# A change to a kernel

A Trainium2 kernel in raw Bass for eight cores. Each change is traced through the code before it is run; then its result is given, and at the end why.

## The inputs

The reference program's inputs, by name, type and shape, before any split over the cores:

~~~text
x: float32 [32, 256, 256]
ctx_1024: float32 [32, 256, 256]
itok_BxS2_4_31999: int32 [32, 256]
ctxb_2048x64: float32 [32, 256, 64]
L0_xattn_A: float32 [64, 64]
L0_xattn_Bmat: float32 [256, 64]
L0_xattn_Cmat: float32 [64, 256]
L0_xattn_W_in: float32 [256, 256]
L0_xattn_b_in: float32 [256]
L0_xattn_W_qkv: float32 [768, 256]
L0_xattn_b_qkv: float32 [768]
L0_xattn_W_o: float32 [256, 256]
L0_xattn_b_o: float32 [256]
L0_xattn_W_prog: float32 [256, 64]
L0_xattn_b_prog: float32 [256]
L0_xattn_g1: float32 [256]
L0_xattn_beta1: float32 [256]
L0_xattn_g2: float32 [256]
L0_xattn_beta2: float32 [256]
~~~

## The kernel

This version passes the check below. Parts that the changes do not touch are left out, as marked.

~~~python
from contextlib import ExitStack
import concourse.bass as bass
from concourse import mybir
F32 = mybir.dt.float32
F32R = mybir.dt.float32r
ALU = mybir.AluOpType
ACT = mybir.ActivationFunctionType
AX = mybir.AxisListType
P = 128
EPS = 1e-5
CORES = 8
def xattn_seq_kernel(nc, x, ctx_in, probs, wkvT, wqT, vectors, pack, rows, wprog, out):
    B, T, H = x.shape
    PR = probs.shape[2]
    S = PR
    HD = 32
    NH = H // HD
    NG = H // P
    NJ = P // HD
    NC = T // P
    SCALE = float(HD) ** -0.5
    TO = P // B
    NK = T // TO
    HV = HD + 1
    NS = 3
    assert TO == 32 and 2 * S == P and pack.shape[1] == 2 * NG * H + NG * S + H + S
    stack = ExitStack()
    with stack:
        def sb(name, shape, dt=F32):
            return stack.enter_context(nc.sbuf_tensor(name, shape, dt))
        def sem(name):
            return stack.enter_context(nc.semaphore(name))
        def sems(name, n):
            return [sem(f"{name}{i}") for i in range(n)]
        ident = sb("ident", [P, P])
        ones = sb("ones", [P, P])
        ones_r = sb("ones_r", [P, P], F32R)
# ... lines 38 to 45 left out
        wprogT = sb("wprogT", [PR, H])
        prob_in = sb("prob_in", [P, B, NC * PR])
        prob_meanT = sb("prob_meanT", [PR, B, TO])
        wu_raw = sb("wu_raw", [P, NG, S])
# ... lines 50 to 57 left out
        aT2 = packed[:, 2 * NG * H + NG * S + H:]
        g1, beta1, bq, bk, bv, g2, beta2, b_in = [vecs[:, i] for i in range(8)]
        x_in = sb("x_in", [P, B, NC, H])
        c_in = sb("c_in", [P, B, NC, H])
        stat1 = sb("stat1", [P, B, 4, 6])
        mv1 = sb("mv1", [P, B, 4, 2])
        rstd1 = sb("rstd1", [P, B, 4])
        xnT = [sb(f"xnT{i}", [P, NG, T]) for i in range(2)]
        cnT = [sb(f"cnT{i}", [P, NG, T]) for i in range(2)]
        qT = [sb(f"qT{i}", [P, NG, T]) for i in range(B)]
        kT = [sb(f"kT{i}", [P, NG, T]) for i in range(B)]
        v_aug = sb("v_aug", [P, B, NC, NH, HV])
        neg_max = sb("neg_max", [P, NG, NC, P])
        neg_maxT = [sb(f"neg_maxT{i}", [P, NG, T], F32R) for i in range(2)]
        probs_exp = [sb(f"probs_exp{i}", [P, NH, NC, T]) for i in range(B)]
        first_max = sb("first_max", [P, NG])
        first_bias = sb("first_bias", [P, NG])
        first_rows = sb("first_rows", [P, NG, T])
        first_probs = sb("first_probs", [P, NG, NC, P])
        resid = sb("resid", [P, NK, H])
        rinv = sb("rinv", [P, NH])
        o_sb = sb("o_sb", [P, NH, HD])
        oT_first = sb("oT_first", [P, NG, P])
        oT = sb("oT", [P, NG, P])
        stat2 = sb("stat2", [P, 6])
        mv2 = sb("mv2", [P, 2])
        nmean2 = sb("nmean2", [P, 1])
        rstd2 = sb("rstd2", [P, 1])
        xn2 = sb("xn2", [P, H])
        xn2T = sb("xn2T", [P, NG, P])
        out_sb = sb("out_sb", [P, 2, H])
        yu = sb("yu", [P, NK, B, TO])
        unit = [stack.enter_context(nc.psum_tensor(f"unit{i}", [P, 4, T], F32)) for i in range(NS)]
        bank = [stack.enter_context(nc.psum_tensor(f"bank{i}", [P, 2, T], F32)) for i in range(2)]
        flat0 = bank[0][:].rearrange("p a b -> p (a b)")
        values_v = flat0[:, 0:NH * HV].rearrange("p (h d) -> p h d", d=HV)
        u_bank = bank[1][S:P, 1, 0:P]
        turn_bank = bank[1][:, 0, :].rearrange("p (g t) -> p g t", g=NG)
        y_bank = [bank[1][:, 1, :]] + [unit[2][:, 2, :]] * (NK - 1)
        z_bank = unit[0][0:S, 0, 0:B]
        out_bank = [unit[1][:, 2 * i, :] for i in range(2)]
        clock_bank = unit[2][P - HD:P, 0:2].rearrange("p a b -> p (a b)")
        consts_pool = sem("consts_pool")
        consts_dve = sem("consts_dve")
        ones_done = sem("ones_done")
        v_ones = sem("v_ones")
        c_loaded = sems("c_loaded", B)
        x_loaded = sems("x_loaded", B)
        vecs_in = sem("vecs_in")
        wkv_in = sem("wkv_in")
        wq_in = sem("wq_in")
        pack_in = sem("pack_in")
        rows_in = sem("rows_in")
        progs_in = sem("progs_in")
        resid_in = sem("resid_in")
        resid_pre = sem("resid_pre")
        c_stat = sems("c_stat", B)
        x_stat = sems("x_stat", B)
        c_moments = sems("c_moments", B)
        x_moments = sems("x_moments", B)
        c_rstd = sems("c_rstd", B)
        x_rstd = sems("x_rstd", B)
        c_normed = sems("c_normed", B)
        x_normed = sems("x_normed", B)
        cT_psum = sem("cT_psum")
        xT_psum = sem("xT_psum")
        k_psum = sem("k_psum")
        q_psum = sem("q_psum")
        v_psum = sem("v_psum")
        turned_psum = sem("turned_psum")
        setup_psum = sem("setup_psum")
        cT_done = sem("cT_done")
        xT_done = sem("xT_done")
        k_done = sem("k_done")
        q_done = sem("q_done")
        v_done = sem("v_done")
        turned_done = sem("turned_done")
        setup_done = sem("setup_done")
        score_psum = sems("score_psum", 2)
        max_done = sem("max_done")
        logit_psum = sems("logit_psum", 2)
        exp_done = sem("exp_done")
        first_psum = sem("first_psum")
# ... lines 141 to 168 left out
        out_done = sem("out_done")
        stored = sems("stored", 2)
        z_ready = sem("z_ready")
        y_ready = sem("y_ready")
        def wait(eng, s, value):
            if value > 0:
                eng.wait_ge(s, value)
# ... lines 176 to 178 left out
        def unit_number(what, s, g, u):
            return 2 * pairs.index((what, s, g)) + u
        def unit_of(what, s, g, u):
            return unit[unit_number(what, s, g, u) % NS]
        singles = [("context", 0), ("x", 0), ("keys", 0), ("queries", 0), ("values", 0), ("context", 1), ("keys", 1), ("x", 1),
                   ("turned", 0), ("queries", 1), ("context", 2), ("values", 1), ("turned", 1), ("x", 2), ("keys", 2),
                   ("context", 3), ("queries", 2), ("turned", 2), ("values", 2), ("x", 3), ("keys", 3), ("turned", 3),
                   ("queries", 3), ("values", 3), ("turned", 4), ("first", 3), ("setup", 0), ("turned", 5),
                   ("first values", 0), ("firstT", 3), ("turned", 6), ("setup", 1), ("turned", 7), ("setup", 2)]
        def bank_number(what, n):
            if (what, n) == ("setup", 2):
                return 1
            return singles.index((what, n)) % 2
        def bank_of(what, n):
            return bank[bank_number(what, n)]
        def bank_before(what, n):
            i = singles.index((what, n))
            same = [one for one in singles[:i] if bank_number(*one) == bank_number(what, n)]
            return same[-1] if same else None
        def single_read(what, n):
            return {"context": (cT_done, n + 1), "x": (xT_done, n + 1), "keys": (k_done, n + 1), "queries": (q_done, n + 1),
                    "values": (v_done, n + 1), "turned": (turned_done, n + 1), "setup": (setup_done, n + 1),
                    "first": (first_exp, 1), "firstT": (firstT_done, 1),
                    "first values": (o_done, 1)}[what]
        last_parts = [(slice(0, H // 2), out_bank[(NK - 1) % 2][:, 0:H // 2]), (slice(H // 2, H), turn_bank[:, 0])]
        block = stack.enter_context(nc.Block())
        @block.sync
        def _(sp):
            def load_c(b):
                sp.dma_start(c_in[:, b], ctx_in[b].rearrange("(c p) h -> p c h", p=P)).then_inc(c_loaded[b], 16)
            def load_x(b):
                sp.dma_start(x_in[:, b], x[b].rearrange("(c p) h -> p c h", p=P)).then_inc(x_loaded[b], 16)
            load_c(0)
            sp.dma_start(vecs[:], vectors).then_inc(vecs_in, 16)
            sp.dma_start(wkv[:], wkvT).then_inc(wkv_in, 16)
            for b in range(1, B):
                load_c(b)
                load_x(b)
            sp.dma_start(packed[:], pack).then_inc(pack_in, 16)
            sp.dma_start(prob_in[:], probs.rearrange("b (p c) s -> p b (c s)", p=P)).then_inc(progs_in, 16)
            sp.dma_start(wprogT[:], wprog).then_inc(progs_in, 16)
            sp.dma_start(row_in[:], rows.unsqueeze(0).broadcast_to([P, 2, H])).then_inc(rows_in, 16)
            for b in range(B):
                sp.dma_start(resid[TO * b:TO * b + TO], x[b].rearrange("(k t) h -> t k h", t=TO)).then_inc(resid_in, 16)
            for k in range(NK):
                sp.wait_ge(out_done, k + 1 + (k == NK - 1))
                sp.dma_start(out[:, TO * k:TO * k + TO], out_sb[:, k % 2]).then_inc(stored[k % 2], 16)
            for n in range(2):
                sp.wait_ge(stored[n], 16 * (NK // 2))
        @block.gpsimd
        def _(pool):
            pool.memset(ident[:], 0.0).then_inc(consts_pool, 1)
            pool.wait_ge(consts_pool, 1)
            pool.affine_select(out=ident[:], in_=ident[:], compare_op=ALU.not_equal, fill=1.0, base=0,
                               pattern=[[-1, P]], channel_multiplier=1).then_inc(consts_pool, 1)
            pool.memset(neg_max[:], 0.0).then_inc(consts_pool, 1)
            pool.wait_ge(consts_dve, 1)
            def deviations(b, first, moments, done):
                pool.wait_ge(moments, 1)
                pool.tensor_tensor(rstd1[:, b, first:first + 2], rstd1[:, b, first:first + 2], minus_half[:], ALU.pow)\
                    .then_inc(done, 1)
            def normalise(src, b, first, rstd, done):
                pool.wait_ge(rstd, 1)
                for c in range(NC):
                    m = first + c
                    last = pool.tensor_scalar(src[:, b, c], src[:, b, c], mv1[:, b, m, 0:1], rstd1[:, b, m:m + 1],
                                              ALU.subtract, ALU.mult)
                last.then_inc(done, 1)
            for b in range(B):
                deviations(b, 2, c_moments[b], c_rstd[b])
                if b == 0:
                    deviations(b, 0, x_moments[b], x_rstd[b])
                if b:
                    normalise(c_in, b, 2, c_rstd[b], c_normed[b])
                    deviations(b, 0, x_moments[b], x_rstd[b])
                    normalise(x_in, b, 0, x_rstd[b], x_normed[b])
            pool.wait_ge(setup_done, 2)
            pool.wait_ge(resid_in, 16 * B)
            for first, last in ((0, 1), (1, NK)):
                pool.tensor_tensor(resid[:, first:last], resid[:, first:last],
                                   bo[:].unsqueeze(1).broadcast_to([P, last - first, H]), ALU.add).then_inc(resid_pre, 1)
            for k in range(NK):
                pool.wait_ge(stats2_done, k + 1)
                pool.tensor_tensor(rstd2[:], rstd2[:], minus_half[:, 0:1], ALU.pow).then_inc(pool_pow2, 1)
                pool.wait_ge(norm2_done, k + 1)
                pool.tensor_tensor(resid[:, k], resid[:, k], mod[:], ALU.add).then_inc(base_done, 1)
        @block.scalar
        def _(act):
            act.dma_start(x_in[:, 0], x[0].rearrange("(c p) h -> p c h", p=P)).then_inc(x_loaded[0], 16)
            act.dma_start(wq[:], wqT).then_inc(wq_in, 16)
            act.wait_ge(consts_dve, 2)
            act.activation(table_seed[:, 0:1], table_seed[:, 1:2], ACT.Exp)
            def context(b):
                act.wait_ge(vecs_in, 16)
                act.wait_ge(cT_psum, b + 1)
                for k in range(NG):
                    last = act.activation(cnT[b % 2][:, k], bank_of("context", b)[:, k], ACT.Identity,
                                          scale=g1[:, k:k + 1], bias=beta1[:, k:k + 1])
                last.then_inc(cT_done, 1)
            def states(b):
                act.wait_ge(xT_psum, b + 1)
                for k in range(NG):
                    last = act.activation(xnT[b % 2][:, k], bank_of("x", b)[:, k], ACT.Identity,
                                          scale=g1[:, k:k + 1], bias=beta1[:, k:k + 1])
                last.then_inc(xT_done, 1)
            def keys(b):
                act.wait_ge(k_psum, b + 1)
                for g in range(NG):
                    last = act.activation(kT[b][:, g], bank_of("keys", b)[:, g], ACT.Identity, bias=bk[:, g:g + 1])
                last.then_inc(k_done, 1)
            def queries(b):
                act.wait_ge(q_psum, b + 1)
                for g in range(NG):
                    last = act.activation(qT[b][:, g], bank_of("queries", b)[:, g], ACT.Identity, bias=bq[:, g:g + 1])
                last.then_inc(q_done, 1)
            def keep_values(b):
                act.wait_ge(v_psum, b + 1)
                act.wait_ge(v_ones, 1)
                for c in range(NC):
                    last = act.activation(v_aug[:, b, c, :, 0:HD],
                                          bank_of("values", b)[:, c].rearrange("p (h d) -> p h d", d=HD), ACT.Identity)
                last.then_inc(v_done, 1)
            def exponentials(s, g, u):
                act.wait_ge(logit_psum[u], 2 * (2 * s + g) + 2)
                act.activation(probs_exp[s][:, NJ * g + 2 * u:NJ * g + 2 * u + 2].rearrange("p j c t -> p (j c) t"),
                               unit_of("logits", s, g, u)[:], ACT.Exp, scale=SCALE).then_inc(exp_done, 1)
            def keep_maxima(s, g):
                act.wait_ge(turned_psum, 2 * s + g + 1)
                act.activation(neg_maxT[s % 2][:, g], bank_of("turned", 2 * s + g)[:, 0], ACT.Identity).then_inc(turned_done, 1)
            def turn_first():
                act.wait_ge(oT_psum, 1)
                act.activation(oT_first[:], turn_bank, ACT.Identity).then_inc(oT_done, 1)
            def setup_input():
                act.wait_ge(setup_psum, 1)
                nat = bank_of("setup", 0)[:, 0, 0:NG * S].rearrange("p (k s) -> p k s", k=NG)
                for k in range(NG):
                    act.activation(wu[:, k], nat[:, k], ACT.Identity, scale=g2[:, k:k + 1])
                act.activation(wu_raw[:], nat, ACT.Identity)
                act.activation(prob_meanT[:], bank_of("setup", 0)[0:PR, 1, 0:B].unsqueeze(2).broadcast_to([PR, B, TO]),
                               ACT.Identity).then_inc(setup_done, 1)
            def first_exponentials():
                act.wait_ge(first_bias_done, 1)
                for g in range(NG):
                    last = act.activation(first_rows[:, g], bank_of("first", B - 1)[:, g], ACT.Exp,
                                          scale=SCALE, bias=first_bias[:, g:g + 1])
                last.then_inc(first_exp, 1)
            def keep_first():
                act.wait_ge(firstT_psum, 1)
                act.activation(first_probs[:].rearrange("p g c t -> p (g c) t"),
                               bank_of("firstT", B - 1)[:].rearrange("p a (c t) -> p (a c) t", t=P), ACT.Identity)\
                    .then_inc(firstT_done, 1)
            context(0)
            keys(0)
            keep_values(0)
            context(1)
            keys(1)
            states(1)
            queries(1)
            exponentials(0, 0, 0)
            context(2)
            keep_values(1)
            exponentials(0, 0, 1)
            states(2)
            keys(2)
            exponentials(0, 1, 0)
            context(3)
            queries(2)
            exponentials(0, 1, 1)
# ... lines 347 to 354 left out
            keep_values(3)
            setup_input()
            first_exponentials()
            exponentials(2, 0, 0)
            exponentials(2, 0, 1)
            keep_first()
            exponentials(2, 1, 0)
            exponentials(2, 1, 1)
            turn_first()
            keep_maxima(3, 0)
            for g in range(NG):
                for u in range(2):
                    exponentials(3, g, u)
            for t in range(1, T):
                act.wait_ge(z_ready, t)
                act.activation(yu[0:S, t // TO, :, t % TO], z_bank, ACT.Silu).then_inc(y_ready, 1)
        @block.vector
        def _(dve):
            dve.memset(minus_half[:], -0.5).then_inc(consts_dve, 1)
            dve.memset(table_seed[:], 0.0).then_inc(consts_dve, 1)
            dve.memset(mean_weight[:], 1.0 / T).then_inc(consts_dve, 1)
            dve.memset(ones[:], 1.0).then_inc(consts_dve, 1)
            dve.memset(v_aug[:, :, :, :, HD:HV], 1.0).then_inc(v_ones, 1)
            dve.memset(yu[0:S, 0, :, 0:1], 0.0).then_inc(y_ready, 1)
            dve.wait_ge(consts_dve, 4)
            dve.tensor_copy(ones_r[:], ones[:]).then_inc(ones_done, 1)
            def statistics(src, b, first, loaded, stat, moments):
                dve.wait_ge(loaded, 16)
                for c in range(NC):
                    ins = dve.bn_stats(stat1[:, b, first + c], src[:, b, c])
                ins.then_inc(stat, 1)
                dve.wait_ge(stat, 1)
                for c in range(NC):
                    ins = dve.bn_aggr(mv1[:, b, first + c], stat1[:, b, first + c])
                ins.then_inc(stat, 1)
                dve.wait_ge(stat, 2)
                dve.tensor_scalar(rstd1[:, b, first:first + 2], mv1[:, b, first:first + 2, 1], EPS, None, ALU.add)\
                    .then_inc(moments, 1)
            def context_statistics(b):
                statistics(c_in, b, 2, c_loaded[b], c_stat[b], c_moments[b])
            def state_statistics(b):
                statistics(x_in, b, 0, x_loaded[b], x_stat[b], x_moments[b])
            def maximum(s, g, u):
                dve.wait_ge(score_psum[u], 2 * (2 * s + g) + 2)
                dve.wait_ge(consts_pool, 3)
                dve.tensor_reduce(neg_max[:, g, :, 2 * HD * u:2 * HD * u + 2 * HD:HD].rearrange("p c j -> p j c"),
                                  unit_of("scores", s, g, u)[:].rearrange("p (j c) t -> p j c t", c=NC),
                                  AX.X, ALU.max, negate=True).then_inc(max_done, 1)
            def keep_maxima(s, g):
                dve.wait_ge(turned_psum, 2 * s + g + 1)
                dve.tensor_copy(neg_maxT[s % 2][:, g], bank_of("turned", 2 * s + g)[:, 0]).then_inc(turned_done, 1)
            def normalise(src, first, rstd, done):
                dve.wait_ge(rstd, 1)
                for c in range(NC):
                    m = first + c
                    last = dve.tensor_scalar(src[:, 0, c], src[:, 0, c], mv1[:, 0, m, 0:1], rstd1[:, 0, m:m + 1],
                                             ALU.subtract, ALU.mult)
                last.then_inc(done, 1)
            context_statistics(0)
            state_statistics(0)
            normalise(c_in, 2, c_rstd[0], c_normed[0])
            normalise(x_in, 0, x_rstd[0], x_normed[0])
            dve.wait_ge(vecs_in, 16)
            dve.wait_ge(xT_psum, 1)
            for k in range(NG):
                last = dve.tensor_scalar(xnT[0][:, k], bank_of("x", 0)[:, k], g1[:, k:k + 1], beta1[:, k:k + 1],
                                         ALU.mult, ALU.add)
            last.then_inc(xT_done, 1)
            context_statistics(1)
            state_statistics(1)
            dve.wait_ge(q_psum, 1)
            for g in range(NG):
                last = dve.tensor_scalar(qT[0][:, g], bank_of("queries", 0)[:, g], bq[:, g:g + 1], None, ALU.add)
            last.then_inc(q_done, 1)
            context_statistics(2)
            def divide_first():
                dve.wait_ge(o_psum, 2)
                dve.reciprocal(rinv[:], values_v[:, :, HD]).then_inc(dve_rinv, 1)
                dve.wait_ge(dve_rinv, 1)
                dve.tensor_tensor(o_sb[:], values_v[:, :, 0:HD], rinv[:].unsqueeze(2).broadcast_to([P, NH, HD]),
                                  ALU.mult).then_inc(o_done, 1)
            def divide(k):
                dve.wait_ge(later_psum, B * k)
                dve.reciprocal(rinv[:], values_v[:, :, HD]).then_inc(later_rinv, 1)
                dve.wait_ge(later_rinv, k)
                dve.tensor_tensor(o_sb[:], values_v[:, :, 0:HD], rinv[:].unsqueeze(2).broadcast_to([P, NH, HD]),
                                  ALU.mult).then_inc(later_o_done, 1)
            def keep_turned(k):
                dve.wait_ge(laterT_psum, NJ * k)
                dve.tensor_copy(oT[:], turn_bank).then_inc(laterT_done, 1)
            def setup_rows():
                dve.wait_ge(rows_in, 16)
                dve.wait_ge(setup_psum, 2)
                dve.tensor_tensor(bo[:], bank_of("setup", 1)[:, 0], row_in[:, 0], ALU.add)
                dve.tensor_tensor(mod[:], bank_of("setup", 1)[:, 1], row_in[:, 1], ALU.add).then_inc(setup_done, 1)
            def setup_shift():
                dve.wait_ge(setup_psum, 3)
                dve.tensor_copy(bu[S:P, :], bank_of("setup", 2)[S:P, 0, 0:1]).then_inc(setup_done, 1)
            def first_maximum():
                dve.wait_ge(first_psum, NJ)
                dve.tensor_reduce(first_max[:], bank_of("first", B - 1)[:], AX.X, ALU.max, negate=True)\
                    .then_inc(first_max_done, 1)
                dve.wait_ge(first_max_done, 1)
                dve.tensor_scalar(first_bias[:], first_max[:], SCALE, None, ALU.mult).then_inc(first_bias_done, 1)
            maximum(0, 0, 0)
            maximum(0, 0, 1)
# ... lines 461 to 488 left out
            def make_rows(k):
                dve.wait_ge(y_psum, B * (k + 1))
                dve.wait_ge(resid_pre, min(k + 1, 2))
                dve.tensor_tensor(resid[:, k], y_bank[k], resid[:, k], ALU.add).then_inc(x1_done, 1)
                dve.wait_ge(x1_done, k + 1)
                dve.bn_stats(stat2[:], resid[:, k]).then_inc(dve_stat2, 1)
                dve.wait_ge(dve_stat2, k + 1)
                dve.bn_aggr(mv2[:], stat2[:]).then_inc(dve_mv2, 1)
                dve.wait_ge(dve_mv2, k + 1)
                dve.tensor_scalar(nmean2[:], mv2[:, 0:1], -1.0, None, ALU.mult)
                dve.tensor_scalar(rstd2[:], mv2[:, 1:2], EPS, None, ALU.add).then_inc(stats2_done, 1)
                dve.wait_ge(pool_pow2, k + 1)
                dve.tensor_scalar(xn2[:], resid[:, k], nmean2[:], rstd2[:], ALU.add, ALU.mult).then_inc(norm2_done, 1)
            def make_input(k):
                dve.wait_ge(x2T_psum, NJ * (k + 1))
                dve.tensor_copy(xn2T[:], turn_bank).then_inc(x2T_done, 1)
                dve.wait_ge(u_psum, 2 * (k + 1))
                dve.tensor_scalar(yu[S:P, k].rearrange("p b t -> p (b t)"), u_bank, bu[S:P, :], None, ALU.add)\
                    .then_inc(u_done, 1)
            def output(k):
                dve.wait_ge(out_psum, B * (k + 1))
                dve.wait_ge(base_done, k + 1)
                wait(dve, stored[k % 2], 16 * (k // 2))
                dve.tensor_tensor(out_sb[:, k % 2], out_bank[k % 2], resid[:, k], ALU.add).then_inc(out_done, 1)
            make_rows(0)
            make_input(0)
# ... lines 515 to 518 left out
                keep_turned(k)
                make_rows(k)
                make_input(k)
                if k < NK - 1:
                    divide(k + 1)
            output(NK - 2)
            k = NK - 1
            dve.wait_ge(base_done, NK)
            dve.wait_ge(stored[k % 2], 16 * (k // 2))
            for n, (cols, src) in enumerate(last_parts):
                dve.wait_ge(out_psum, B * (NK - 1) + n + 1)
                dve.tensor_tensor(out_sb[:, k % 2, cols], src, resid[:, k, cols], ALU.add).then_inc(out_done, 1)
        @block.tensor
        def _(pe):
            def raise_clock(n):
                for _ in range(n):
                    pe.matmul(bank[0][:, 0, 0:P], ident[:], ident[:], start=True, stop=True)
            def take_bank(what, n):
                if bank_before(what, n):
                    pe.wait_ge(*single_read(*bank_before(what, n)))
                return bank_of(what, n)
            def take_units(what, s, g):
                for u in range(2):
                    i = unit_number(what, s, g, u)
                    if i >= NS:
                        before, s1, g1_ = pairs[(i - NS) // 2]
                        pe.wait_ge(max_done if before == "scores" else exp_done, 4 * s1 + 2 * g1_ + (i - NS) % 2 + 1)
            def transposes(src, b, dst):
                for c in range(NC):
                    for k in range(NG):
                        last = pe.transpose(dst[:, k, P * c:P * c + P], src[:, b, c, P * k:P * k + P], ident[:])
                return last
            def context_transposed(b):
                pe.wait_ge(c_normed[b], 1)
                transposes(c_in, b, take_bank("context", b)).then_inc(cT_psum, 1)
            def x_transposed(b):
                pe.wait_ge(x_normed[b], 1)
                transposes(x_in, b, take_bank("x", b)).then_inc(xT_psum, 1)
            def keys(b):
                pe.wait_ge(wkv_in, 16)
                pe.wait_ge(cT_done, b + 1)
                dst = take_bank("keys", b)
                for g in range(NG):
                    for k in range(NG):
                        last = pe.matmul(dst[:, g], wkv[:, k, P * g:P * g + P], cnT[b % 2][:, k],
                                         start=(k == 0), stop=(k == NG - 1))
                last.then_inc(k_psum, 1)
            def queries(b):
                pe.wait_ge(wq_in, 16)
                pe.wait_ge(xT_done, b + 1)
                dst = take_bank("queries", b)
                for g in range(NG):
                    for k in range(NG):
                        last = pe.matmul(dst[:, g], wq[:, k, P * g:P * g + P], xnT[b % 2][:, k],
                                         start=(k == 0), stop=(k == NG - 1))
                last.then_inc(q_psum, 1)
            def project_values(b):
                dst = take_bank("values", b)
                for c in range(NC):
                    for k in range(NG):
                        last = pe.matmul(dst[:, c], cnT[b % 2][:, k, P * c:P * c + P], wkv[:, k, H:2 * H],
                                         start=(k == 0), stop=(k == NG - 1))
                last.then_inc(v_psum, 1)
            def head_rows(j):
                return slice(HD * j, HD * j + HD)
            def scores(s, g):
                pe.wait_ge(k_done, s + 1)
                pe.wait_ge(q_done, s + 1)
                take_units("scores", s, g)
                for c in range(NC):
                    for j in range(NJ):
                        prod = pe.matmul(unit_of("scores", s, g, j // 2)[:, 2 * (j % 2) + c],
                                         qT[s][head_rows(j), g, P * c:P * c + P], kT[s][head_rows(j), g],
                                         start=True, stop=True, tile_position=(HD * j, 0))
                        if c == NC - 1:
                            prod.then_inc(score_psum[j // 2], 1)
            def maxima(s, g):
                pe.wait_ge(max_done, 4 * s + 2 * g + 2)
                dst = take_bank("turned", 2 * s + g)
                for c in range(NC):
                    last = pe.transpose(dst[:, 0, P * c:P * c + P], neg_max[:, g, c], ident[:])
                last.then_inc(turned_psum, 1)
            def logits(s, g):
                pe.wait_ge(turned_done, 2 * s + g + 1)
                pe.wait_ge(ones_done, 1)
                take_units("logits", s, g)
                for c in range(NC):
                    for j in range(NJ):
                        pe.matmul(unit_of("logits", s, g, j // 2)[:, 2 * (j % 2) + c],
                                  kT[s][head_rows(j), g, P * c:P * c + P], qT[s][head_rows(j), g],
                                  start=True, stop=False, tile_position=(HD * j, 0))
                    for j in range(NJ):
                        prod = pe.matmul(unit_of("logits", s, g, j // 2)[:, 2 * (j % 2) + c],
                                         ones_r[head_rows(j)], neg_maxT[s % 2][head_rows(j), g],
                                         start=False, stop=True, tile_position=(HD * j, 0))
                        if c == NC - 1:
                            prod.then_inc(logit_psum[j // 2], 1)
            def setup(n):
                dst = take_bank("setup", n)
                if n == 0:
                    pe.wait_ge(pack_in, 16)
                    for k in range(NG):
                        for m in range(NG):
                            pe.matmul(dst[:, 0, S * k:S * k + S], win_nat[:, m, P * k:P * k + P], bmat[:, m],
                                      start=(m == 0), stop=(m == NG - 1))
                    pe.wait_ge(progs_in, 16 * 2)
                    for b in range(B):
                        for c in range(NC):
                            last = pe.matmul(dst[0:PR, 1, b:b + 1], prob_in[:, b, PR * c:PR * c + PR], mean_weight[:],
                                             start=(c == 0), stop=(c == NC - 1))
                elif n == 1:
                    pe.wait_ge(setup_done, 1)
                    for k in range(NG):
                        pe.matmul(dst[:, 0], bv[:, k:k + 1].broadcast_to([P, P]), woT[:, k],
                                  start=(k == 0), stop=(k == NG - 1))
                    last = pe.matmul(dst[:, 1], prob_meanT[:].rearrange("p b t -> p (b t)"), wprogT[:],
                                     start=True, stop=True)
                else:
                    for k in range(NG):
                        pe.matmul(dst[S:P, 0, 0:1], wu_raw[:, k], beta2[:, k:k + 1], start=(k == 0), stop=False)
                    for m in range(NG):
                        last = pe.matmul(dst[S:P, 0, 0:1], bmat[:, m], b_in[:, m:m + 1], start=False, stop=(m == NG - 1))
                last.then_inc(setup_psum, 1)
            def first_scores():
                e = B - 1
                pe.wait_ge(k_done, e + 1)
                pe.wait_ge(q_done, e + 1)
                dst = take_bank("first", e)
                for g in range(NG):
                    for j in range(NJ):
                        prod = pe.matmul(dst[head_rows(j), g], qT[e][head_rows(j), g, 0:TO], kT[e][head_rows(j), g],
                                         start=True, stop=True, tile_position=(HD * j, HD * j))
                        if g == NG - 1:
                            prod.then_inc(first_psum, 1)
            def first_transposed():
                pe.wait_ge(first_exp, 1)
                dst = take_bank("firstT", B - 1)
                for g in range(NG):
                    for c in range(NC):
                        last = pe.transpose(dst[:, g, P * c:P * c + P], first_rows[:, g, P * c:P * c + P], ident[:])
                last.then_inc(firstT_psum, 1)
            def values_first(first):
                for h in range(NH):
                    g, j = divmod(h, NJ)
                    for c in range(NC):
                        for b in (first, first + 1):
                            if b == B - 1:
                                weights = first_probs[:, g, c, TO * j:TO * j + TO]
                            else:
                                weights = probs_exp[b][:, h, c, 0:TO]
                            last = pe.matmul(values_v[TO * b:TO * b + TO, h], weights, v_aug[:, b, c, h],
                                             start=(c == 0), stop=(c == NC - 1), tile_position=(0, TO * b))
                last.then_inc(o_psum, 1)
            def values(k, b, h, c):
                prod = pe.matmul(values_v[TO * b:TO * b + TO, h], probs_exp[b][:, h, c, TO * k:TO * k + TO],
                                 v_aug[:, b, c, h], start=(c == 0), stop=(c == NC - 1), tile_position=(0, TO * b))
                if h == NH - 1 and c == NC - 1:
                    prod.then_inc(later_psum, 1)
            def two_batches(k, first, heads):
                for h in heads:
                    for c in range(NC):
                        for b in (first, first + 1):
                            values(k, b, h, c)
            def half_head(k, n):
                if n == 0:
                    pe.wait_ge(later_o_done, k - 1)
                for b in range(B):
                    values(k, b, n // NC, n % NC)
            def out_transposed():
                pe.wait_ge(o_done, 1)
                for g in range(NG):
                    last = pe.transpose(turn_bank[:, g], o_sb[:].rearrange("p h d -> p (h d)")[:, P * g:P * g + P],
                                        ident[:])
                last.then_inc(oT_psum, 1)
            def first_project(part):
                cols, g = slice(H // 2 * (part // 2), H // 2 * (part // 2) + H // 2), part % 2
                if part == 0:
                    pe.wait_ge(oT_done, 1)
                prod = pe.matmul(y_bank[0][:, cols], oT_first[:, g], woT[:, g, cols], start=(g == 0), stop=(g == NG - 1))
                if part == 3:
                    prod.then_inc(y_psum, B)
            def first_norm_transposed():
                pe.wait_ge(norm2_done, 1)
                for g in range(NG):
                    last = pe.transpose(turn_bank[:, g], xn2[:, P * g:P * g + P], ident[:])
                last.then_inc(x2T_psum, NJ)
            def scan_input(k, g):
                if g == 0:
                    pe.wait_ge(x2T_done, k + 1)
                for i in range(2):
                    prod = pe.matmul(u_bank[HD * i:HD * i + HD], wu[:, g, HD * i:HD * i + HD], xn2T[:, g],
                                     start=(g == 0), stop=(g == NG - 1), tile_position=(0, S + HD * i))
                    if g == NG - 1:
                        prod.then_inc(u_psum, 1)
            def keep_clock_tiled(columns):
                pe.matmul(clock_bank[:, 0:columns], aT2[:, 0:HD], woT[:, 0, 0:columns], start=True, stop=True,
                          tile_position=(0, P - HD))
            def keep_clock_before(n):
                for _ in range(n):
                    pe.matmul(flat0[0:HD, NH * HV:2 * T], aT2[:, 0:HD], woT[:, 0, 0:2 * T - NH * HV], start=True, stop=True,
                              tile_position=(0, 0))
            def turned(src, g, done):
                for i in range(NJ):
                    at = P * g + HD * i
                    prod = pe.matmul(turn_bank[HD * i:HD * i + HD, g], src[:, at:at + HD], ident[:],
                                     start=True, stop=True, tile_position=(0, HD * i))
                    if g == NG - 1:
                        prod.then_inc(done, 1)
            def o_turned(k, g):
                if g == 0:
                    pe.wait_ge(later_o_done, k)
                    pe.wait_ge(u_done, k)
                turned(o_sb[:].rearrange("p h d -> p (h d)"), g, laterT_psum)
            def norm_turned(k, g):
                if g == 0:
                    pe.wait_ge(norm2_done, k + 1)
                turned(xn2[:], g, x2T_psum)
            def project(k, part):
                n, g = divmod(part, 2)
                if part == 0:
                    pe.wait_ge(laterT_done, k)
                cols = slice(H // 2 * n, H // 2 * n + H // 2)
                for b in range(B):
                    prod = pe.matmul(y_bank[k][TO * b:TO * b + TO, cols], oT[:, g, TO * b:TO * b + TO], woT[:, g, cols],
                                     start=(g == 0), stop=(g == NG - 1), tile_position=(0, TO * b))
                    if part == 3:
                        prod.then_inc(y_psum, 1)
            def output(k, n):
                if n == 0:
                    wait(pe, out_done, k - 1)
                cols = slice(H // 2 * n, H // 2 * n + H // 2)
                for b in range(B):
                    prod = pe.matmul(out_bank[k % 2][TO * b:TO * b + TO, cols], yu[:, k, b], c2[:, cols],
                                     start=True, stop=True, tile_position=(0, TO * b))
                    if n == 1:
                        prod.then_inc(out_psum, 1)
# ... lines 755 to 794 left out
            maxima(2, 1)
            take_bank("first values", 0)
            pe.wait_ge(exp_done, 8)
            pe.wait_ge(v_done, B)
# ... lines 799 to 824 left out
            def values_beside(k, parts):
                for n in parts:
                    half_head(k, n)
                keep_clock_tiled(192 if len(parts) < 2 else 160)
            def beside_step_first(at):
                parts = {10: 0, 13: 1, 18: 2, 19: 3, 20: 4, 21: 5, 22: 6, 23: 7, 24: 8, 25: 9, 28: 10, 31: 11}
# ... lines 831 to 845 left out
                elif at in parts:
                    values_beside(2, [parts[at]])
                else:
                    keep_clock_tiled(240)
            def beside_step_second(at):
# ... lines 851 to 870 left out
                elif at == 31:
                    values_beside(3, [14, 15])
                else:
                    keep_clock_tiled(240)
            def beside_step(k, at):
# ... lines 876 to 892 left out
                elif k < NK - 1 and at in parts:
                    values_beside(k + 1, [parts[at]])
                else:
                    keep_clock_tiled(240)
            for t in range(1, T):
# ... lines 898 to 907 left out
                elif k == 2:
                    beside_step_second(at)
                else:
                    beside_step(k, at)
            pe.wait_ge(out_done, NK - 2)
            pe.wait_ge(y_ready, T)
            for cols, dst in last_parts:
                pe.matmul(dst, yu[:, NK - 1].rearrange("p b t -> p (b t)"), c2[:, cols], start=True, stop=True)\
                    .then_inc(out_psum, 1)
_BATCHED = ["x", "ctx_1024", "ctxb_2048x64"]
def kernel(**inputs):
# ... lines 919 to 922 left out
    given = {name: np.asarray(value) for name, value in inputs.items()}
    w = {name[len("L0_xattn_"):]: value for name, value in given.items() if name.startswith("L0_xattn_")}
    H = w["W_o"].shape[0]
    def halves(a):
        return a.reshape(2, 128, a.shape[1]).transpose(1, 0, 2)
    def column(v):
        return v.reshape(2, 128).T
    shared = {
        "wkvT": halves(w["W_qkv"][H:3 * H].T),
        "wqT": halves(w["W_qkv"][0:H].T),
        "vectors": np.stack([column(v) for v in (w["g1"], w["beta1"], w["b_qkv"][0:H], w["b_qkv"][H:2 * H],
                                                 w["b_qkv"][2 * H:3 * H], w["g2"], w["beta2"], w["b_in"])], axis=1),
        "pack": np.concatenate([halves(w["W_o"].T).reshape(128, -1), halves(w["W_in"]).reshape(128, -1),
# ... lines 936 to 945 left out
        for core in range(CORES):
# ... lines 947 to 949 left out
        for core in range(CORES):
            maps[core][f"in_{name}"] = a
    for name in _BATCHED + list(shared):
        one = maps[0][f"in_{name}"]
        args.append(nc.dram_tensor(f"in_{name}", one.shape, mb.dt.from_np(one.dtype), kind="ExternalInput").ap())
    out = nc.dram_tensor("out_0", (share,) + given["x"].shape[1:], mb.dt.float32, kind="ExternalOutput").ap()
# ... lines 956 to 959 left out
~~~

## The check

Each version is built for the chip and then run in the instruction-level simulator with its race detector on. The run must end, and the outputs must be finite and agree with the reference within bounds. A version can fail by a data race, a semaphore race, a deadlock, NaN or inf, wrong values, a read of memory that it has not written, or a refusal by the build. The simulator fills memory that was never written with NaN and refuses most reads of bytes that still belong to an earlier tile.

## Change 1, to the kernel above

~~~diff
--- before.py
+++ after.py
@@ -102,6 +102,8 @@
         ones_done = sem("ones_done")
         v_ones = sem("v_ones")
         c_loaded = sems("c_loaded", B)
+        c_first = sems("c_first", NC)
+        c_second_half = sem("c_second_half")
         x_loaded = sems("x_loaded", B)
         vecs_in = sem("vecs_in")
         wkv_in = sem("wkv_in")
@@ -208,7 +210,7 @@
                 sp.dma_start(c_in[:, b], ctx_in[b].rearrange("(c p) h -> p c h", p=P)).then_inc(c_loaded[b], 16)
             def load_x(b):
                 sp.dma_start(x_in[:, b], x[b].rearrange("(c p) h -> p c h", p=P)).then_inc(x_loaded[b], 16)
-            load_c(0)
+            sp.dma_start(c_in[:, 0, 0], ctx_in[0, 0:P]).then_inc(c_first[0], 16)
             sp.dma_start(vecs[:], vectors).then_inc(vecs_in, 16)
             sp.dma_start(wkv[:], wkvT).then_inc(wkv_in, 16)
             for b in range(1, B):
@@ -264,6 +266,7 @@
                 pool.tensor_tensor(resid[:, k], resid[:, k], mod[:], ALU.add).then_inc(base_done, 1)
         @block.scalar
         def _(act):
+            act.dma_start(c_in[:, 0, 1], ctx_in[0, P:T]).then_inc(c_first[1], 16)
             act.dma_start(x_in[:, 0], x[0].rearrange("(c p) h -> p c h", p=P)).then_inc(x_loaded[0], 16)
             act.dma_start(wq[:], wqT).then_inc(wq_in, 16)
             act.wait_ge(consts_dve, 2)
@@ -271,7 +274,7 @@
             def context(b):
                 act.wait_ge(vecs_in, 16)
                 act.wait_ge(cT_psum, b + 1)
-                for k in range(NG):
+                for k in range(NG if b else 1):
                     last = act.activation(cnT[b % 2][:, k], bank_of("context", b)[:, k], ACT.Identity,
                                           scale=g1[:, k:k + 1], bias=beta1[:, k:k + 1])
                 last.then_inc(cT_done, 1)
@@ -379,8 +382,8 @@
             dve.wait_ge(consts_dve, 4)
             dve.tensor_copy(ones_r[:], ones[:]).then_inc(ones_done, 1)
             def statistics(src, b, first, loaded, stat, moments):
-                dve.wait_ge(loaded, 16)
                 for c in range(NC):
+                    dve.wait_ge(loaded[c % len(loaded)], 16)
                     ins = dve.bn_stats(stat1[:, b, first + c], src[:, b, c])
                 ins.then_inc(stat, 1)
                 dve.wait_ge(stat, 1)
@@ -391,9 +394,9 @@
                 dve.tensor_scalar(rstd1[:, b, first:first + 2], mv1[:, b, first:first + 2, 1], EPS, None, ALU.add)\
                     .then_inc(moments, 1)
             def context_statistics(b):
-                statistics(c_in, b, 2, c_loaded[b], c_stat[b], c_moments[b])
+                statistics(c_in, b, 2, [c_loaded[b]] if b else c_first, c_stat[b], c_moments[b])
             def state_statistics(b):
-                statistics(x_in, b, 0, x_loaded[b], x_stat[b], x_moments[b])
+                statistics(x_in, b, 0, [x_loaded[b]], x_stat[b], x_moments[b])
             def maximum(s, g, u):
                 dve.wait_ge(score_psum[u], 2 * (2 * s + g) + 2)
                 dve.wait_ge(consts_pool, 3)
@@ -407,14 +410,16 @@
                 dve.wait_ge(rstd, 1)
                 for c in range(NC):
                     m = first + c
-                    last = dve.tensor_scalar(src[:, 0, c], src[:, 0, c], mv1[:, 0, m, 0:1], rstd1[:, 0, m:m + 1],
-                                             ALU.subtract, ALU.mult)
-                last.then_inc(done, 1)
+                    dve.tensor_scalar(src[:, 0, c], src[:, 0, c], mv1[:, 0, m, 0:1], rstd1[:, 0, m:m + 1],
+                                      ALU.subtract, ALU.mult).then_inc(done, 1)
             context_statistics(0)
             state_statistics(0)
             normalise(c_in, 2, c_rstd[0], c_normed[0])
             normalise(x_in, 0, x_rstd[0], x_normed[0])
             dve.wait_ge(vecs_in, 16)
+            dve.wait_ge(cT_psum, 1)
+            dve.tensor_scalar(cnT[0][:, 1], bank_of("context", 0)[:, 1], g1[:, 1:2], beta1[:, 1:2], ALU.mult, ALU.add)\
+                .then_inc(c_second_half, 1)
             dve.wait_ge(xT_psum, 1)
             for k in range(NG):
                 last = dve.tensor_scalar(xnT[0][:, k], bank_of("x", 0)[:, k], g1[:, k:k + 1], beta1[:, k:k + 1],
@@ -543,20 +548,21 @@
                     if i >= NS:
                         before, s1, g1_ = pairs[(i - NS) // 2]
                         pe.wait_ge(max_done if before == "scores" else exp_done, 4 * s1 + 2 * g1_ + (i - NS) % 2 + 1)
-            def transposes(src, b, dst):
+            def transposes(src, b, dst, normed):
                 for c in range(NC):
+                    pe.wait_ge(normed, 1 if b else c + 1)
                     for k in range(NG):
                         last = pe.transpose(dst[:, k, P * c:P * c + P], src[:, b, c, P * k:P * k + P], ident[:])
                 return last
             def context_transposed(b):
-                pe.wait_ge(c_normed[b], 1)
-                transposes(c_in, b, take_bank("context", b)).then_inc(cT_psum, 1)
+                transposes(c_in, b, take_bank("context", b), c_normed[b]).then_inc(cT_psum, 1)
             def x_transposed(b):
-                pe.wait_ge(x_normed[b], 1)
-                transposes(x_in, b, take_bank("x", b)).then_inc(xT_psum, 1)
+                transposes(x_in, b, take_bank("x", b), x_normed[b]).then_inc(xT_psum, 1)
             def keys(b):
                 pe.wait_ge(wkv_in, 16)
                 pe.wait_ge(cT_done, b + 1)
+                if b == 0:
+                    pe.wait_ge(c_second_half, 1)
                 dst = take_bank("keys", b)
                 for g in range(NG):
                     for k in range(NG):
~~~

### Trace

1. The diff, in order.
 - New semaphores `c_first[0..1]` and `c_second_half`.
 - SP: `load_c(0)` becomes a DMA of rows 0:128 into `c_in[:, 0, 0]`, raising `c_first[0]`.
 - ACT: a DMA of `ctx_in[0, P:T]` into `c_in[:, 0, 1]`, raising `c_first[1]`.
 - ACT `context(0)`: one trip, k=0 only.
 - DVE `statistics`: a wait per chunk on a list of semaphores, with both callers adapted.
 - DVE `normalise`: one increment per chunk.
 - DVE: a new `tensor_scalar` from `bank_of("context", 0)[:, 1]` to `cnT[0][:, 1]`, raising `c_second_half`.
 - PE `transposes`: the normed wait moves inside the c loop, with both callers adapted.
 - PE `keys(0)`: an extra wait on `c_second_half`.

2. Loads. The head, last dim and tiling asserts give TO=32, B=4, P=128; `halves` and `column` give H=256 and NG=2. `flat0` must hold `bank[0]`, `[P, 2, T]`. The transposes write `P * c:P * c + P` of the T axis for c < NC = T/P, and the deviations slice `first:first + 2` together with `stat1`'s size 4 fixes NC=2, so T=256. The old load sent row c*128+p to `c_in[p, 0, c]`. The new pair sends rows 0:128 to chunk 0 and 128:256 to chunk 1. Every byte of `c_in[:, 0]` is still written under that name. Shapes are [128, 256] on both sides.

3. Can the chunk waits pass early? For batch 0, c=0 waits `c_first[0] >= 16` and c=1 waits `c_first[1] >= 16`. Each semaphore belongs to a single DMA, so 16 means all of that DMA landed, as the Trainium skill's DMA page states. For other batches and for x the list has one entry, so `c % 1` is 0 and the wait is repeated on the same value. `c_loaded[0]` loses its increment; its printed reader was `statistics`, which for b=0 now takes `c_first`. The Pool `normalise` waits on `rstd`, only for b of 1 to 3. This closes.

4. Normed counts. DVE now raises `c_normed[0]` to 1 after chunk 0 and 2 after chunk 1, and `x_normed[0]` likewise. PE waits 1 before chunk 0's transposes and 2 before chunk 1's. Each increment sits on the instruction that wrote its own chunk, all on one in-order engine, so value 1 can only mean chunk 0. For b=1..3 the Pool raises once, on the last chunk, and PE waits 1 twice. No different increments can meet one wait. `take_bank` now precedes the normed wait; both waits are on PE before the first write, so their exchange loses nothing.

5. Does the new DVE wait on `cT_psum` make a cycle? DVE has already issued `normalise(c_in)` and `normalise(x_in)`, so `c_normed[0]` reaches 2 without needing anything later. PE transposes context 0 into bank 0, with `bank_before` None, and raises `cT_psum` to 1. DVE proceeds, then waits `xT_psum` 1, fed by `x_normed[0]` = 2. `x` 0 has index 1 and an empty predecessor in bank 1. `keys(0)` needs `cT_done` 1 from ACT and `c_second_half` 1 from DVE; ACT's waits there are `vecs_in` and `cT_psum`. No cycle.

6. The new DVE operand. One PSUM tensor input, fp32, two [P, 1] fp32 scalars from `vecs`, SBUF output: the same form as the x line that follows. `vecs_in` is awaited just above. Legal. It neighbours the x `tensor_scalar` work and shares no output with it.

7. Consumers of `cnT[0]`. `keys(0)` reads k=0 and k=1 after both semaphores. `project_values(0)` has no wait of its own on the halves; the printed `singles` order and the bank chain put values 0 after keys 0 in bank 0: `take_bank("values", 0)` waits `k_done` 1, which follows the keys products. Context 2 rewrites `cnT[0]` after `cT_psum` 3, issued behind values 0 on PE, whose matmuls complete in order. Bank 0 reuse by keys 0 waits for `cT_done` 1 and the added `c_second_half`, so PE does not overwrite DVE's half.

8. What about the two readers of bank 0 against each other? ACT runs
 `act.wait_ge(cT_psum, b + 1)` then `act.activation(cnT[b % 2][:, k], bank_of("context", b)[:, k], ...)` with k=0.
 DVE runs `dve.wait_ge(cT_psum, 1)` then `dve.tensor_scalar(cnT[0][:, 1], bank_of("context", 0)[:, 1], ...)`.
 `bank[0]` is [128, 2, 256] fp32: 2 * 256 * 4 = 2048 bytes per partition, exactly one PSUM bank. ACT reads bytes 0 to 1023 and DVE bytes 1024 to 2047 of the same bank, on all 128 partitions, so on all four quadrants.

9. Is anything ordering these two? Both are released by the same increment, PE's last transpose. ACT's only other waits are `vecs_in` and its start-up; DVE has finished issuing the x normalisation, which may hold it a little past `cT_psum`. DVE does not wait `cT_done`, and ACT does not wait `c_second_half`. Only PE waits for both, afterwards. Nothing separates them in either direction.

10. Do disjoint columns and read-only access rescue it? The Trainium skill's PSUM page says that two different engines on one bank and quadrant at once raise a collision, ScalarE read with VectorE read included, at disjoint columns too, and that the readers get wrong data. So the split across halves does not separate them. In the printed former code context 0 was read by ACT alone, with DVE reading x 0 in `bank[1]`; that separation is what the change drops.

11. Other places: `queries(0)` and x reads stay in bank 1 with DVE alone. ACT's added DMA only precedes others on its queue. `c_first` and `c_second_half` grow the semaphore count by three; no SBUF growth.

12. Weighing. Data flow, counts and waits hold everywhere else. The one fault is the unordered pair in bank 0 between ACT and DVE, released by the same semaphore, which makes overlap likely on the ordinary schedule. Whether the detector treats two reads as a conflict is the remaining doubt. The forecast is a PSUM bank conflict between ACT's `context(0)` and DVE's second half.

Verdict before the run: it fails with a data race (chance of passing: 34 in 100).

### Result

The version failed with a data race.

~~~text
PsumBankConflict: PSUM bank conflict (core 0): Activation READ(bank0) and the earlier DVE READ(bank0) both use PSUM bank 6, partitions 0-31, and nothing orders them: the earlier instruction is DVE instruction #22 and engine Activation is only synchronized with DVE instructions through #19.
Prior Instruction I-826 : DVE TensorScalarPtr wait:S[cT_psum]>=1 out=[dt.float32@cnT0_set+256:[[512, 128], [1, 256]]] in=[dt.float32@bank0_set+256:[[512, 128], [1, 256]], dt.float32@vecs_set+1:[[16, 128], [1, 1]], dt.float32@vecs_set+3:[[16, 128], [1, 1]]] op0=AluOpType.mult reverse0=False op1=AluOpType.add reverse1=False apply_transpose=False is_tensor_scalar_addr=False is_scalar_tensor_tensor=False is_tensor_tensor_scan=False negate_second_output=False  update:S[c_second_half]++1
Current Instruction I-175 : ACT Activation wait:S[cT_psum]>=1 out=[dt.float32@cnT0_set:[[512, 128], [1, 256]]] in=[dt.float32@bank0_set:[[512, 128], [1, 256]], dt.float32@vecs_set+2:[[16, 128], [1, 1]], dt.float32@vecs_set:[[16, 128], [1, 1]], 0] func=ActivationFunctionType.Identity  update:S[cT_done]++1
~~~

## Trying a fix

Steps 8 to 10 found this fault: I-826 (DVE) and I-175 (Activation) both wait `cT_psum` >= 1 and read `bank0_set`, PSUM bank 6. A separate bank for DVE's half removes the conflict and keeps the two reads unserialised; `unit[0]` is unused until `scores(0, 0)`.

~~~diff
--- before.py
+++ after.py
@@ -98,4 +98,5 @@
         out_bank = [unit[1][:, 2 * i, :] for i in range(2)]
         clock_bank = unit[2][P - HD:P, 0:2].rearrange("p a b -> p (a b)")
+        context_half = unit[0][:, 0, :]
         consts_pool = sem("consts_pool")
         consts_dve = sem("consts_dve")
@@ -419,5 +420,5 @@
             dve.wait_ge(vecs_in, 16)
             dve.wait_ge(cT_psum, 1)
-            dve.tensor_scalar(cnT[0][:, 1], bank_of("context", 0)[:, 1], g1[:, 1:2], beta1[:, 1:2], ALU.mult, ALU.add)\
+            dve.tensor_scalar(cnT[0][:, 1], context_half, g1[:, 1:2], beta1[:, 1:2], ALU.mult, ALU.add)\
                 .then_inc(c_second_half, 1)
             dve.wait_ge(xT_psum, 1)
@@ -553,5 +554,6 @@
                     pe.wait_ge(normed, 1 if b else c + 1)
                     for k in range(NG):
-                        last = pe.transpose(dst[:, k, P * c:P * c + P], src[:, b, c, P * k:P * k + P], ident[:])
+                        half = context_half if src is c_in and b == 0 and k == 1 else dst[:, k]
+                        last = pe.transpose(half[:, P * c:P * c + P], src[:, b, c, P * k:P * k + P], ident[:])
                 return last
             def context_transposed(b):
~~~

ACT now reads `bank[0]` and DVE reads `unit[0]`, so the pair shares no bank. The last transpose still raises `cT_psum` after both halves. `keys(0)` waits `c_second_half`, and its product feeds `k_done`, which `scores(0, 0)` awaits before it writes `unit[0]`. No PSUM is added. The remaining risk is a left-out PE line that writes `unit[0]` earlier, which looks unlikely. Chance of passing: 90 in 100.

The patched version passed the check.

The pass confirms that context 0's two reads no longer conflict. It was not run on a chip. The patch cures the fault by giving DVE's half its own bank; it keeps the split and the overlap, and adds no wait. The cause's "`unit[0]` is unused until `scores(0, 0)`" is a reading that rests partly on left-out lines, among them `pairs` and PE's early calls. No other printed place needs mending.

## Why change 1 failed

The rule that decides the case stands on the Trainium skill's PSUM page: two engines on one bank and quadrant at once collide, ScalarE read against VectorE read and disjoint columns included. Colliding readers mostly get wrong data and the run ends with status 1004, so on a chip the results can be wrong when the reads overlap; no chip run is shown. Before the change ACT alone read context 0.

The trace in hindsight. The forecast was right. Steps 8 to 10 decided it. The message settles the open doubt in step 12: the detector does treat two reads of one bank as a conflict. The "x reads" of step 11 have to be taken as those of batch 0, since for batches 1 to 3 ACT's `states` reads x. Steps 5 and 7 rest on the order of PE's early calls, which is left out; the patched version passed, which agrees with them but tests neither alone.

To carry over. When the evacuation of one PSUM tensor is split between ScalarE and VectorE, add up the tensor's bytes per partition: halves that share a 2 KiB bank and quadrant need an order between the engines, or separate banks or quadrants, even if both engines only read disjoint columns.
